# A change to a kernel

A Trainium2 kernel in raw Bass. Each change is traced through the code before it is run; then its result is given, and at the end why.

## The kernel

This version passes the check below. Parts that the changes do not touch are left out, as marked.

~~~python
import concourse.bass as bass
from concourse import mybir
from contextlib import ExitStack
def conv_attn_ssm_moe(nc, x, xT, dw1, pw1, b1, dw2, pw2, b2, gamma, w_zdt, w_xbc, conv_w, conv_b,
                      dt_bias, a_log, d_skip, gnorm_w, norm_w, w_outT, routerT, w1T, w3T, w2T, out):
    fp32, bf16, f32r = mybir.dt.float32, mybir.dt.bfloat16, mybir.dt.float32r
    ALU, ACT, AX = mybir.AluOpType, mybir.ActivationFunctionType, mybir.AxisListType
    P = 128
    TILES = x.shape[0] // P
    NT = 8
    SEQ = NT * P
    C = x.shape[1]
    H, HD, NS = 8, 32, 32
    DI = H * HD
    TAPS = 4
    LAG = 5
    ATANH = [1.0, 0.33333157962211934, 0.20012429465084794, 0.1398064909942622, 0.14087686162896493]
    E, TOP = 8, 2
    HID = w1T.shape[2]
    HC = [(P * k, min(P, HID - P * k)) for k in range(-(-HID // P))]
# ... lines 21 to 26 stand in the diff
    PAD = TOP * TOKENS
    LN_EPS, RMS_EPS, FLT_EPS = 1e-5, 1e-5, 1.1920928955078125e-07
    ctx = ExitStack()
    with ctx:
        def sb(name, shape, dt=fp32):
            return ctx.enter_context(nc.sbuf_tensor(name, shape, dt))
# ... lines 33 to 38 left out
        tri = sb("tri", [P, P])
        ones = sb("ones", [P, P])
# ... lines 41 to 52 left out
        XT, X = sb("XT", [P, SEQ]), sb("X", [P, NT, C])
        QH, QL = sb("QH", [P, SEQ], f32r), sb("QL", [P, SEQ], f32r)
        V = sb("V", [P, NT, C])
# ... lines 56 to 66 left out
        SX = sb("SX", [P, 2, 3, 2 * P])
# ... lines 68 to 85 left out
        SQ, SS = sb("SQ", [P, DI]), sb("SS", [P, 1])
        RY = sb("RY", [P, 2, 2])
        YT = sb("YT", [P, 2, P])
        T2 = sb("T2", [P, TILES, C])
        BN2, MV2 = sb("BN2", [P, NT, 6]), sb("MV2", [P, NT, 2])
        rs2 = sb("rs2", [P, 3, NT])
        XA = sb("XA", [P, TOP, NT, ROW])
        VT = sb("VT", [P, 4 * P])
        rT = sb("rT", [P, 64])
        LG, PB, OHS, SA, PM = (sb(n, [P, NT, E]) for n in ("LG", "PB", "OHS", "SA", "PM"))
# ... lines 96 to 99 left out
        r8 = sb("r8", [P, 6, NT])
        PCT = sb("PCT", [P, 2, NT, E])
        OFF = sb("OFF", [P, NT + 1, E])
        iota8, ebase = sb("iota8", [P, E]), sb("ebase", [P, E])
        TOK = sb("TOK", [P, NT])
        SLF = sb("SLF", [P, TOP, NT])
        SL = sb("SL", [P, TOP, NT], mybir.dt.uint32)
        ZT = sb("ZT", [P, 2 * E, ROW])
        ZI = sb("ZI", [P, E], mybir.dt.uint32)
        pidx = sb("pidx", [P, 1])
# ... lines 110 to 116 stand in the diff
        TBI = sb("TBI", [P, 2, SLOTS + 1], mybir.dt.int32)
        W1, W3 = sb("W1", [P, E * HID]), sb("W3", [P, E * HID])
        W2 = sb("W2", [P, E, len(HC), C])
        GX = sb("GX", [P, GROUP, ROW])
# ... lines 121 to 123 left out
        HT = V[:].rearrange("p t c -> p (t c)")[:, 0:2 * len(HC) * P].rearrange("p (a k t) -> p a k t", a=2, t=P)
        YE = sb("YE", [P, GROUP, C])
        DIX = sb("DIX", [P, GROUP, 1], mybir.dt.uint32)
        GATE = sb("GATE", [P, GROUP, 1])
        xg = nc.dram_tensor("rows_by_expert", [E * REGION + E * P, ROW], fp32, kind="Internal").ap()
        yg = nc.dram_tensor("results_by_choice", [PAD + 2 * E * P, C], fp32, kind="Internal").ap()
        pX, pY = ps("pX", [P, 2 * 512]), ps("pY", [P, 2 * 512])
        pa, pb, pc, pd = (ps(n, [P, 512]) for n in ("pa", "pb", "pc", "pd"))
        S = {}
# ... lines 133 to 136 left out
        def s(name):
            if name not in S:
                S[name] = sem(name)
            return S[name]
        def upto(eng, name, base, c):
            if not isinstance(base, int):
                eng.wait_ge(s(name), base + c)
            elif base + c > 0:
                eng.wait_ge(s(name), min(base + c, TILES))
        def apart(eng):
            eng.sem_inc(s("apart"), 1)
        class Steps:
            def __init__(self, eng, name, base, c, tiles, per_tile):
                self.eng, self.sem, self.n = eng, s(name), 0
                self.start, self.total = base * per_tile + c * per_tile, tiles * per_tile
            def then(self, ins, last=False):
                self.n += 1
                assert self.n < self.total
                if last:
                    ins.then_inc(self.sem, self.total - self.n + 1)
                    self.n = self.total
                else:
                    ins.then_inc(self.sem, 1)
                self.eng.wait_ge(self.sem, self.start + self.n)
        def there(base, c):
            return not isinstance(base, int) or 0 <= base + c < TILES
        block = ctx.enter_context(nc.Block())
        def batches(eng, step):
            for i in range(2 * NT):
                step(i // NT * NT, i % NT)
# ... lines 167 to 173 stand in the diff
        def _(sp):
            def load(dst, src):
                sp.dma_start(dst, src).then_inc(s("loaded"), 16)
            row = lambda v, n: v.rearrange("(a n) -> a n", a=1).broadcast_to([P, n])
            sp.dma_start(XT[:], xT[0:P, :]).then_inc(s("xT_loaded"), 16)
            xtok = x.rearrange("(t p) c -> p t c", p=P)
            for h in range(2):
                half = slice(h * NT // 2, (h + 1) * NT // 2)
                sp.dma_start(X[:, half, :], xtok[:, half, :]).then_inc(s(f"x{h}_loaded"), 16)
# ... lines 183 to 188 left out
            sp.wait_ge(s("zeroed"), 1)
            load(cw[:, 0:2, :], conv_w[0:2 * P, :].rearrange("(m p) k -> p m k", p=P))
            load(cw[0:2 * NS, 2, :], conv_w[2 * P:, :])
            for m in range(3):
                part = conv_b[m * P:min((m + 1) * P, DI + 2 * NS)]
# ... lines 194 to 200 left out
            def load_expert(dst, src):
                sp.dma_start(dst, src).then_inc(s("experts_loaded"), 16)
# ... lines 203 to 206 left out
            def step(base):
                upto(sp, "t_ready", base, NT // 2)
                sp.dma_start(X[:, 0:NT // 2, :], xtok[:, bass.ds(base + NT, NT // 2), :]).then_inc(s("x0_loaded"), 16)
                upto(sp, "projected", base, NT)
                sp.dma_start(XT[:], xT[bass.ds(base * 16 + P, P), :]).then_inc(s("xT_loaded"), 16)
                upto(sp, "t_ready", base, NT)
                sp.dma_start(X[:, NT // 2:, :], xtok[:, bass.ds(base + NT + NT // 2, NT // 2), :]).then_inc(s("x1_loaded"), 16)
            step(0)
            with sp.Fori(NT, TILES - 2 * NT + 1, NT) as base:
# ... lines 216 to 228 stand in the diff
                    sp.wait_ge(s("gxt_ps"), t + j + 1 - GROUP)
                    sp.wait_ge(s("dix_ready"), t + j + 1 - GROUP)
# ... lines 231 to 237 stand in the diff
                sp.wait_ge(s(f"ye{j}_scattered"), 16 // GROUP * SLOTS)
            def y_load(b):
                for c_ in range(TOP):
                    src = yg[bass.ds(b * NT * P + c_ * TOKENS, NT * P), :].rearrange("(t p) c -> p t c", p=P)
                    sp.dma_start(Y01[b % len(Y01)][c_], src).then_inc(s(f"y{b % len(Y01)}_loaded"), 16)
            for b in range(TILES // NT):
                if b >= len(Y01):
                    sp.wait_ge(s("added"), b + 1 - len(Y01))
                y_load(b)
        @block.tensor
        def _(pe):
            mm = nc.tensor.matmul
# ... lines 250 to 257 left out
            def rows_of_x(base, grp):
                upto(pe, "xa_ready", base, 4 * grp - 4)
                upto(pe, "st_ready", base, 2)
                upto(pe, "yo_ready", base, 2)
                if grp:
                    upto(pe, "lg_ready", base, -4)
                for j in range(4):
                    last = nc.tensor.transpose(pd[:, P * j:P * j + P], XA[:, 0, 4 * grp + j, 0:C], ident[:])
                last.then_inc(s("vT_ps"), 4)
            def logits(base, grp):
                upto(pe, "vT_ready", base, 4 * grp - 4)
# ... lines 269 to 274 stand in the diff
                front_a, front_b = i % 2 == 1 and there(base, fa), i % 2 == 0 and there(base, fb)
                decays = i % 2 == 1 and there(base, k)
                par, half = (k // 2) % 2, k % 2
                tk = slice(P * half, P * half + P)
# ... lines 279 to 298 left out
                if front_b:
                    upto(pe, "xnT_ready", base, fb + 2)
                    upto(pe, "t2_ready", base, e)
                    mm(pb[:, 0:DI + H], XNT[:, 0:P], wz[:], start=True, stop=True).then_inc(s("z_ps"), 1)
                    upto(pe, "st_ready", base, k)
                    upto(pe, "yo_ready", base, k)
                    mm(pd[:, 0:DI + H], XNT[:, P:2 * P], wz[:], start=True, stop=True).then_inc(s("z_ps"), 1)
# ... lines 306 to 392 left out
                if front_a:
# ... lines 394 to 399 left out
                    mm(pY[:, 0:256], wx[:, 2 * P:3 * P], XNT[:], start=True, stop=True).then_inc(s("xbc2_ps"), 2)
                if there(base, k):
# ... lines 402 to 407 left out
                    if i == 7 and there(base, -NT):
                        upto(pe, "lg_ready", base, 0)
                    if k % NT != 0:
                        mm(pd[:, 0:DI], CTP[:, par, tk], ST[:], start=True, stop=True)
                    last = mm(pd[:, DI:2 * DI], BNAT[:], XW[:], start=k % NT == 0, stop=True, skip_group_check=True)
                    last.then_inc(s("state_ps"), 1)
# ... lines 414 to 422 stand in the diff
                    mm(pc[:, 0:64], tri[:], AD[:], start=True, stop=True, skip_group_check=True)
                    mm(pc[:, 64:128], ones[:], AD[:], start=True, stop=True, skip_group_check=True).then_inc(s("cum_ps"), 2)
            pe.wait_ge(s("q_setup"), 1)
            pe.wait_ge(s("xT_loaded"), 16)
            project_q()
# ... lines 428 to 434 stand in the diff
                nc.tensor.transpose(pa[:, 0:P], GX[:, j, 0:C], ident[:]).then_inc(s("gxt_ps"), 1)
            def experts_of(t):
                packed = pe.value_load(TBI[0:1, 1, bass.ds(t, 1)], min_val=0, max_val=E ** DIGITS - 1)
                return [packed // E ** j % E for j in range(DIGITS)]
            def hidden(n, par, expert, between):
                pe.wait_ge(s("gxt_ready"), n)
                cols = bass.ds(expert * HID, HID)
                mm(pX[:, 512 * par:512 * par + HID], GXT[:, par, :], W1[:, cols], start=True, stop=True).then_inc(s("h1_ps"), 1)
                between()
                mm(pY[:, 512 * par:512 * par + HID], GXT[:, par, :], W3[:, cols], start=True, stop=True).then_inc(s("h3_ps"), 1)
            def hidden_T(n, par):
                pe.wait_ge(s("hh_ready"), n)
                if not (isinstance(n, int) and n == 1):
                    pe.wait_ge(s("hT_ready"), n - 1)
                for k, (h0, hn) in enumerate(HC):
                    last = nc.tensor.transpose(pc[0:hn, P * k:P * k + P], HH[:, par, h0:h0 + hn], ident[:])
# ... lines 451 to 460 stand in the diff
                for j in range(GROUP):
                    def between():
                        if not (isinstance(t, int) and t + j == SLOTS - 1):
                            x_T(t, j + 1)
                        if not (isinstance(t, int) and t + j == 0):
                            hidden_T(t + j, (j - 1) % 2)
# ... lines 467 to 475 stand in the diff
            result(SLOTS - 1, 0, experts[0])
            hidden_T(SLOTS, 1)
            result(SLOTS, 1, experts[1])
        @block.scalar
        def _(act):
            A = nc.scalar.activation
# ... lines 482 to 489 left out
            def step(base, i):
# ... lines 491 to 495 left out
                if decays:
                    upto(act, "cum1", base, k + 2)
                    A(ECUM[:, kpar], CT[:, 0:16].rearrange("p (a b) -> p a b", a=2), ACT.Exp)
                    A(ETOT[:, kpar], CT[:, 64:80].rearrange("p (a b) -> p a b", a=2), ACT.Exp).then_inc(s("ecum_ready"), 2)
                    upto(act, "sx_ready", base, k + 2)
                    A(CTP[0:NS, kpar, :], SX[NS:2 * NS, kpar, 2, :], ACT.Copy).then_inc(s("bc_ready"), 2)
                    upto(act, "dec_in", base, k + 2)
                    A(DEC[:, kpar], R1b[:], ACT.Exp).then_inc(s("dec_exp"), 2)
                if there(base, o):
                    upto(act, "pT_ps", base, o + 1)
                    upto(act, "o_ps", base, o)
                    A(PT[:], pY[:], ACT.Copy).then_inc(s("pt_act"), 1)
                if decays:
                    upto(act, "ct3_ps", base, k + 2)
                    A(CT3[0:48, kpar, :], pb[:, :].bitcast(bf16)[0:48, 0:P], ACT.Copy)
                    A(NCT3[0:48, kpar, :], pb[:, :].bitcast(bf16)[0:48, 0:P], ACT.Copy, scale=-1.0).then_inc(s("ct3_ready"), 2)
# ... lines 512 to 532 left out
                if there(base, i):
# ... lines 534 to 536 left out
                    A(PR[:], pX[:], ACT.Exp, bias=NM[:, i:i + 1], accum_out=RS[:, i:i + 1]).then_inc(s("exp_ready"), 1)
                if there(base, e):
                    upto(act, "yg_ready", base, e + 1)
                    upto(act, "sst_ready", base, e)
                    A(SQ[:], YG[:], ACT.Square, accum_out=SS[:]).then_inc(s("ss_ready"), 1)
                    upto(act, "yT_ps", base, e + 1)
                    A(YT[:].rearrange("p a b -> p (a b)"), pb[:, 0:DI], ACT.Copy).then_inc(s("yT_ready"), 1)
                if front_a:
                    upto(act, "xnT_ps", base, fa + 2)
                    A(XNT[:], pc[:, 0:2 * P], ACT.Copy).then_inc(s("xnT_ready"), 2)
                if there(base, k):
                    upto(act, "d_ps", base, k + 1)
                    A(ED[:].rearrange("p h t -> p (h t)"), pY[:], ACT.Exp).then_inc(s("expD_ready"), 1)
# ... lines 550 to 553 left out
                if i == 7 and there(base, -NT):
                    rows_of_x(base, 1)
                    upto(act, "xa_ready", base, 0)
                    A(XA[:, 1, :, 0:C], XA[:, 0, :, 0:C], ACT.Copy).then_inc(s("xa_copied"), NT)
# ... lines 558 to 561 left out
                if front_a:
                    fo = (fa % NT) * P + TAPS - 1
                    upto(act, "xbc01_ps", base, fa + 2)
                    A(XBC[:, 0:2, fo:fo + 256], pc[:].rearrange("p (m t) -> p m t", m=2), ACT.Copy).then_inc(s("xbc01_evac"), 2)
                    upto(act, "xbc2_ps", base, fa + 2)
                    A(XBC[:, 2, fo:fo + 256], pY[:, 0:256], ACT.Copy).then_inc(s("xbc2_evac"), 2)
                    upto(act, "xbc2_evac", base, fa + 2)
                    upto(act, "sx_ready", base, fa)
                    for m in range(3):
                        last = A(CV[:, m, :], XBC[:, m, fo:fo + 256], ACT.Identity, bias=cb[:, m:m + 1], scale=cw[:, m, 3:4])
                        if m == 1:
                            last.then_inc(s("cv01_evac"), 2)
                    last.then_inc(s("cv_evac"), 2)
                if i == 6 and there(base, -NT):
# ... lines 576 to 585 stand in the diff
                    A(V[:].rearrange("p j c -> p (j c)"), pX[:], ACT.Copy).then_inc(s("v_copied"), NT)
                if front_b:
                    upto(act, "conv_ready", base, fb + 2)
                    upto(act, "sx_ready", base, fb)
# ... lines 590 to 595 stand in the diff
                A(VT[:], pd[:], ACT.Copy).then_inc(s("vT_ready"), 4)
            act.wait_ge(s("qps"), NT)
            take_q()
            act.wait_ge(s("loaded"), 16 * NLOAD)
            A(hrow[:, 1, :], hrow[:, 1, :], ACT.Exp).then_inc(s("a_exp"), 1)
            batches(act, step)
            def rows_T(n, par):
                act.wait_ge(s("gxt_ps"), n)
                A(GXT[:, par, :], pa[:, 0:P], ACT.Copy).then_inc(s("gxt_ready"), 1)
            def silu(n, par):
                act.wait_ge(s("h1_ps"), n)
                A(SH[:, par, :], pX[:, 512 * par:512 * par + HID], ACT.Silu).then_inc(s("silu_ready"), 1)
            def gate(t, j):
                n = t + j + 1
                act.wait_ge(s("y_ps"), n)
# ... lines 611 to 617 stand in the diff
                        rows_T(t + j + 2, (j + 1) % 2)
                    silu(t + j + 1, j % 2)
                    if j >= 2:
# ... lines 621 to 630 stand in the diff
                gate(SLOTS - GROUP, GROUP - j)
            for b in range(TILES // NT):
                tiles = slice(b * NT, b * NT + NT)
                act.wait_ge(s("added"), b + 1)
                act.dma_start(out.rearrange("(t p) c -> p t c", p=P)[:, tiles, :], T2[:, tiles, :]).then_inc(s("stored"), 16)
            act.wait_ge(s("stored"), 16 * (TILES // NT))
        @block.gpsimd
        def _(pool):
# ... lines 639 to 660 left out
            g.memset(EXPERT[:], 0.0).then_inc(s("iotas"), 1)
            g.memset(ZT[:], 0.0).then_inc(s("zt_ready"), 1)
# ... lines 663 to 667 left out
            g.iota(TB[:, 0, 0:2 * E], [[P, 2 * E]], base=PAD, channel_multiplier=1, **lazy).then_inc(s("iotas"), 1)
            pool.wait_ge(s("iotas"), 2)
            pool.wait_ge(s("zt_ready"), 1)
            g.tensor_copy(ZT[:, :, C + 1], TB[:, 0, 0:2 * E]).then_inc(s("zt_ready"), 1)
            g.tensor_scalar(ebase[:], iota8[:], float(REGION), -1.0, ALU.mult, ALU.add).then_inc(s("iotas"), 1)
            def norm_for_experts(base):
                upto(pool, "mv2_ready", base, 0)
                steps = Steps(pool, "norm2_steps", base, -NT, NT, 1)
# ... lines 676 to 680 left out
                g.tensor_scalar(rs2[:, 2, :], rs2[:, 0, :], -1.0, 1.0, ALU.mult, ALU.mult).then_inc(s("rstd2_ready"), NT)
            def step(base, i):
                o, k, e = i - 1, i - LAG, i - LAG - 1
                fn = i - 2
                par, half = (k // 2) % 2, k % 2
                if there(base, k):
                    b3 = lambda t: t[:, par, half, :, None].broadcast_to([P, H, HD])
                    v3 = lambda t: t[:, 0:DI].rearrange("p (h d) -> p h d", h=H)
                    if k % NT != 0:
                        upto(pool, "st_ready", base, k)
                        upto(pool, "ecum_ready", base, k + 1)
                        g.tensor_tensor(v3(STE)[0:NS], v3(ST)[0:NS], ETOT[0:NS, par, half, :, None].broadcast_to([NS, H, HD]), ALU.mult).then_inc(s("ste_ready"), 1)
# ... lines 693 to 705 left out
                if there(base, e):
# ... lines 707 to 709 left out
                    g.tensor_scalar(RY[:, 0, 0:1], SS[:], 1.0 / DI, RMS_EPS, ALU.mult, ALU.add).then_inc(s("sst_ready"), 1)
# ... lines 711 to 715 left out
                if 3 <= i <= 5 and there(base, -2 * NT):
                    if i == 3:
                        upto(pool, "slots_ready", base, -NT)
                        upto(pool, "xb_ready", base, -NT)
# ... lines 720 to 726 stand in the diff
                    mean, var = MV[:, fn % NT:fn % NT + 2, 0], MV[:, fn % NT:fn % NT + 2, 1]
                    upto(pool, "mv_ready", base, fn + 2)
                    steps = Steps(pool, "norm_steps", base, fn, 2, 2)
                    upto(pool, "tr_ready", base, fn)
                    apart(pool)
# ... lines 732 to 734 left out
                    steps.then(g.tensor_tensor(st[:, 4, 0:4], st[:, 0, 0:4], mhalf[:, 0:1].broadcast_to([P, 4]), ALU.pow), True)
                    apart(pool)
                    g.tensor_scalar(st[:, 6, 0:2], st[:, 4, 0:2], 1.0, 1.0, ALU.mult, ALU.add)
                    g.tensor_tensor(st[:, 5, 0:4].rearrange("p (a b) -> p a b", a=2), st[:, 4, 0:4].rearrange("p (a b) -> p a b", a=2),
                                    st[:, 2, None, 0:2].broadcast_to([P, 2, 2]), ALU.mult).then_inc(s("norm_ready"), 2)
# ... lines 740 to 754 stand in the diff
        def _(dve):
            v = nc.vector
            tt, ts, stt = v.tensor_tensor, v.tensor_scalar, v.scalar_tensor_tensor
# ... lines 758 to 762 left out
            def route_a(base):
                bc = lambda a: a[:, :, None].broadcast_to([P, NT, E])
                steps = Steps(dve, "route_a_steps", base, -2 * NT, NT, 4)
                then = steps.then
                v.tensor_copy(XA[:, 0, :, C + 1], TOK[:])
                ts(XA[:, 1, :, C + 1], TOK[:], float(TOKENS), None, ALU.add)
                upto(dve, "pexp_ready", base, -NT)
                then(v.tensor_reduce(r8[:, 1, :], PB[:], AX.X, ALU.add))
# ... lines 771 to 801 stand in the diff
                for c_ in range(TOP):
# ... lines 803 to 808 stand in the diff
                front_a, front_b = i % 2 == 1 and there(base, fa), i % 2 == 0 and there(base, fb)
                decays = i % 2 == 1 and there(base, k)
                par, half = (k // 2) % 2, k % 2
                fpar = (fb // 2) % 2
                b3 = lambda t: t[:, par, half, :, None].broadcast_to([P, H, HD])
# ... lines 814 to 819 left out
                if decays:
                    upto(dve, "th_ready", base, k + 2)
                    stt(SX[:, par].rearrange("p a b -> p (a b)"), TH[:].rearrange("p a b -> p (a b)"), 1.0, CV[:].rearrange("p a b -> p (a b)"), ALU.add, ALU.mult).then_inc(s("sx_ready"), 2)
# ... lines 823 to 825 left out
                    tt(R1b[:], p3(64), CUM, ALU.subtract).then_inc(s("dec_in"), 2)
                    upto(dve, "cum2", base, k + 2)
                    tt(R1[:], CUM, C3[:, 0], ALU.subtract).then_inc(s("cum3"), 2)
# ... lines 829 to 831 left out
                    tt(C3[:, 2], R1[:], C3[:, 1], ALU.subtract).then_inc(s("c3_ready"), 2)
# ... lines 833 to 839 left out
                if there(base, i):
                    upto(dve, "s_ready", base, i + 1)
                    v.tensor_reduce(NM[:, i:i + 1], pX[:], AX.X, ALU.max, negate=True).then_inc(s("nm_ready"), 1)
                if front_b:
                    for j in range(2):
                        bank = (pb, pd)[j]
                        upto(dve, "tz_ready", base, fb + j + 1)
                        stt(SZ[:, fpar, j, :], TZ[:, j, :], 1.0, bank[:, 0:DI], ALU.add, ALU.mult).then_inc(s("sz_ready"), 1)
                        tt(dts[:, 0, j, :], bank[:, DI:DI + H], hrow[:, 0, :], ALU.add).then_inc(s("u_ready"), 1)
                    upto(dve, "u_ready", base, fb + 2)
                    stt(dts[:, 1], dts[:, 0], -1.0, dts[:, 0], ALU.mult, ALU.min).then_inc(s("nau_ready"), 2)
                    ts(dts[:, 3], dts[:, 0], 0.0, None, ALU.max)
                    upto(dve, "conv_tap2", base, fb + 2)
                    steps = Steps(dve, "softplus_steps", base, fb, 2, 8)
                    upto(dve, "enau_ready", base, fb + 2)
                    ts(dts[:, 4], dts[:, 2], 2.0, None, ALU.add).then_inc(s("e2_ready"), 2)
# ... lines 856 to 869 left out
                if there(base, k):
# ... lines 871 to 873 left out
                    tt(v3(XDT[:, k % 2, :]), v3(pa), b3(DT), ALU.mult).then_inc(s("xdt_ready"), 1)
                if front_b:
                    steps.then(tt(dts[:, 6], dts[:, 5], dts[:, 5], ALU.mult))
# ... lines 877 to 885 stand in the diff
                    steps.then(stt(dts[:, 8], dts[:, 7], ATANH[3], dts[:, 6], ALU.add, ALU.mult))
                    conv(1, 1)
                    steps.then(stt(dts[:, 7], dts[:, 8], ATANH[2], dts[:, 6], ALU.add, ALU.mult))
                    conv(1, 2).then_inc(s("conv_tap1"), 2)
                    steps.then(stt(dts[:, 8], dts[:, 7], ATANH[1], dts[:, 6], ALU.add, ALU.mult))
# ... lines 891 to 895 left out
                if there(base, o):
                    upto(dve, "rcp_ready", base, o + 1)
                    ts(RG[:, o % NT:o % NT + 1], RG[:, o % NT:o % NT + 1], pcol[:, 4:5], None, ALU.mult).then_inc(s("rg_ready"), 1)
                if front_b:
                    upto(dve, "cum_ps", base, fb)
                    stt(AD[:, 0:16].rearrange("p (a b) -> p a b", a=2), DT[:, fpar], -1.0, hrow[:, 1:2, :].broadcast_to([P, 2, H]), ALU.mult, ALU.mult).then_inc(s("ad_ready"), 2)
                if there(base, k):
# ... lines 903 to 905 left out
                    tt(M[:], ED[:], GT[:, None, :].broadcast_to([P, H, P]), ALU.mult).then_inc(s("m_ready"), 1)
                if there(base, o):
# ... lines 908 to 914 left out
                    stt(TA[:, o % NT, :], pa[:, 0:C], RG[:, o % NT:o % NT + 1], X[:, o % NT, :], ALU.mult, ALU.add).then_inc(s("t_ready"), 1)
                if there(base, e):
# ... lines 917 to 920 left out
                    stt(t2, pb[:, 0:C], RY[:, 1, 0:1], TR[:, e % NT, :], ALU.mult, ALU.add).then_inc(s("t2_ready"), 1)
# ... lines 922 to 942 left out
                if front_b:
                    upto(dve, "cum_ps", base, fb + 2)
                    upto(dve, "dec_exp", base, fb)
                    v.tensor_copy(CT[:], pc[:, 0:P]).then_inc(s("cum1"), 2)
                if i == 2 and there(base, -2 * NT):
                    upto(dve, "places_ps", base, -NT)
                    v.tensor_copy(PCT[:].rearrange("p m a b -> p (m a b)"), pc[:, P:2 * P]).then_inc(s("places_read"), NT)
                if there(base, k) and k % NT != 0:
                    upto(dve, "state_ps", base, k + 1)
                    upto(dve, "y2_ready", base, k)
                    tt(v3(YO), v3(pd), b3(ECUM), ALU.mult).then_inc(s("yo_ready"), 1)
# ... lines 954 to 959 left out
                if there(base, k):
                    if k % NT != 0:
                        upto(dve, "ste_ready", base, k + 1)
                        tt(ST[0:NS, :], STE[0:NS, :], pd[0:NS, DI:2 * DI], ALU.add).then_inc(s("st_ready"), 1)
                    else:
                        upto(dve, "state_ps", base, k + 1)
# ... lines 966 to 975 stand in the diff
            dve.wait_ge(s("q_loaded"), 16 * 5)
            ts(pw1s[:], pw1s[:], pcol[:, 0:1], None, ALU.mult)
            ts(pw2s[:], pw2s[:], pcol[:, 1:2], None, ALU.mult).then_inc(s("q_setup"), 1)
# ... lines 979 to 987 left out
            ts(cb[:], cb[:], 0.5, None, ALU.mult)
            for m in range(2):
                last = ts(wo[:, m, :], wo[:, m, :], gw[:, m:m + 1], None, ALU.mult)
            for m in range(2):
# ... lines 992 to 1028 stand in the diff
                tt(HH[:, par, :], SH[:, par, :], pY[:, 512 * par:512 * par + HID], ALU.mult).then_inc(s("hh_ready"), 1)
            def turned(n, par):
                dve.wait_ge(s("hT_ps"), n)
                v.tensor_copy(HT[:, par].rearrange("p k t -> p (k t)"), pc[:, 0:P * len(HC)]).then_inc(s("hT_ready"), 1)
            def take_gates(t, j):
# ... lines 1034 to 1037 left out
                v.tensor_copy(GATE[:, j, :], GX[:, j, C:C + 1]).then_inc(s("dix_ready"), 1)
            def group(t):
                for j in range(GROUP):
                    if not (isinstance(t, int) and t + j == 0):
# ... lines 1042 to 1049 stand in the diff
            for b in range(TILES // NT):
                dve.wait_ge(s(f"y{b % len(Y01)}_loaded"), 16 * TOP * (b // len(Y01) + 1))
                tiles = T2[:, b * NT:b * NT + NT, :]
                tt(Y01[b % len(Y01)][0], Y01[b % len(Y01)][0], Y01[b % len(Y01)][1], ALU.add).then_inc(s("y_added"), 1)
                dve.wait_ge(s("y_added"), b + 1)
                tt(tiles, tiles, Y01[b % len(Y01)][0], ALU.add).then_inc(s("added"), 1)
# ... lines 1056 to 1092 left out
~~~

## The check

Each version is built for the chip and then run in the instruction-level simulator with its race detector on. The run must end, and the outputs must be finite and agree with the reference within bounds. A version can fail by a data race, a semaphore race, a deadlock, NaN or inf, wrong values, a read of memory that it has not written, or a refusal by the build. The simulator fills memory that was never written with NaN and refuses most reads of bytes that still belong to an earlier tile.

## Change 1, to the kernel above

~~~diff
--- before.py
+++ after.py
@@ -21,6 +21,9 @@
     TOKENS = TILES * P
     REGION = TOKENS + P
     SLOTS = TOP * TILES + E
+    EARLY = TILES - 2 * NT
+    FULL = TOP * EARLY - E
+    LATE = 44
     ROW = C + 2
     GROUP = 4
     DIGITS = GROUP + 2
@@ -110,7 +113,8 @@
         NTE, CTE = sb("NTE", [P, E]), sb("CTE", [P, E])
         NTI = sb("NTI", [P, E], mybir.dt.int32)
         itile = sb("itile", [P, SLOTS])
-        GE = SX[:].rearrange("p a m t -> p (a m t)")[:, 0:SLOTS * E].rearrange("p (t e) -> p t e", e=E)
+        GE = sb("GE", [P, FULL, E])
+        PRE = sb("PRE", [P, E + 1])
         TB = sb("TB", [P, 3, SLOTS])
         EXPERT = sb("EXPERT", [P, SLOTS + DIGITS])
         DIGS = sb("DIGS", [P, SLOTS + 1])
@@ -167,7 +171,7 @@
             with eng.Fori(2 * NT, TILES - 2 * NT + 1, NT) as base:
                 for i in range(NT):
                     step(base, i)
-            for i in range(3 * NT - 1):
+            for i in range(2 * NT - 2):
                 step(TILES - NT + i // NT * NT, i % NT)
         NLOAD = 2 + 3 + 2 + 3 + 3 + 2 + 1 + 1
         @block.sync
@@ -216,13 +220,8 @@
                 step(base)
             sp.wait_ge(s("zt_ready"), 2)
             sp.dma_start(xg[E * REGION:, :].rearrange("(t p) c -> p t c", p=P), ZT[:, E:, :]).then_inc(s("filled_up"), 16)
-            sp.wait_ge(s("zi_ready"), 1)
-            for x_ in range(E):
-                row = sp.value_load(ZI[0:1, x_:x_ + 1], min_val=x_ * REGION, max_val=x_ * REGION + TOKENS)
-                sp.dma_start(xg[bass.ds(row, P), :], ZT[:, x_, :]).then_inc(s("filled_up"), 16)
-            sp.wait_ge(s("table_ready"), 1)
-            sp.wait_ge(s("scattered"), 16 * TOP * TILES)
-            sp.wait_ge(s("filled_up"), 16 * (E + 1))
+            sp.wait_ge(s("table0_ready"), 1)
+            sp.wait_ge(s("scattered"), 16 * TOP * EARLY)
             def fetch(t, j):
                 row = sp.value_load(TBI[0:1, 0, bass.ds(t + j, 1)], min_val=0, max_val=E * REGION + (E - 1) * P)
                 if not (isinstance(t, int) and t == 0):
@@ -231,7 +230,17 @@
                 sp.dma_start(GX[:, j, :], xg[bass.ds(row, P), :]).then_inc(s(f"gx{j}_loaded"), 16)
             for j in range(GROUP):
                 fetch(0, j)
-            with sp.Fori(GROUP, SLOTS - GROUP + 1, GROUP) as t:
+            with sp.Fori(GROUP, FULL - GROUP + 1, GROUP) as t:
+                for j in range(GROUP):
+                    fetch(t, j)
+            sp.wait_ge(s("zi_ready"), 1)
+            for x_ in range(E):
+                row = sp.value_load(ZI[0:1, x_:x_ + 1], min_val=x_ * REGION, max_val=x_ * REGION + TOKENS)
+                sp.dma_start(xg[bass.ds(row, P), :], ZT[:, x_, :]).then_inc(s("filled_up"), 16)
+            sp.wait_ge(s("table1_ready"), 1)
+            sp.wait_ge(s("scattered_late"), 16 * TOP * (TILES - EARLY))
+            sp.wait_ge(s("filled_up"), 16 * (E + 1))
+            with sp.Fori(FULL, SLOTS - GROUP + 1, GROUP) as t:
                 for j in range(GROUP):
                     fetch(t, j)
             for j in range(GROUP):
@@ -269,6 +278,22 @@
                 for j in range(4):
                     last = mm(pd[:, 64 * j:64 * j + 64], VT[:, P * j:P * j + P], rT[:], start=True, stop=True, skip_group_check=True)
                 last.then_inc(s("logits_ps"), 4)
+            def places(bank):
+                for m, l in enumerate((tri, ones)):
+                    last = mm(bank[:, 128 + 64 * m:192 + 64 * m], l[:], OHS[:].rearrange("p a b -> p (a b)"), start=True, stop=True, skip_group_check=True)
+                last.then_inc(s("places_ps"), NT)
+            def late(n):
+                if n == 3:
+                    rows_of_x(TILES, 0)
+                if n == 4:
+                    logits(TILES, 0)
+                if n == 6:
+                    rows_of_x(TILES, 1)
+                if n == 7:
+                    logits(TILES, 1)
+                if n == 15:
+                    pe.wait_ge(s("onehot_ready"), TILES)
+                    places(pd)
             def step(base, i):
                 o, k, e = i - 1, i - LAG, i - LAG - 1
                 fa, fb = i - 3, i - 4
@@ -414,9 +439,7 @@
                 if i == 2 and there(base, -2 * NT):
                     upto(pe, "onehot_ready", base, -NT)
                     upto(pe, "y2_ready", base, e + 1)
-                    for m, l in enumerate((tri, ones)):
-                        last = mm(pc[:, 128 + 64 * m:192 + 64 * m], l[:], OHS[:].rearrange("p a b -> p (a b)"), start=True, stop=True, skip_group_check=True)
-                    last.then_inc(s("places_ps"), NT)
+                    places(pc)
                 if front_b:
                     upto(pe, "ad_ready", base, fb + 2)
                     upto(pe, "y2_ready", base, e + 1)
@@ -428,7 +451,7 @@
             pe.wait_ge(s("consts"), 1)
             batches(pe, step)
             pe.wait_ge(s("experts_loaded"), 16 * 5)
-            pe.wait_ge(s("table_ready"), 1)
+            pe.wait_ge(s("table0_ready"), 1)
             def x_T(t, j):
                 j, t = j % GROUP, t + j // GROUP * GROUP
                 pe.wait_ge(s(f"gx{j}_loaded"), t * 4 + 16)
@@ -451,10 +474,10 @@
                 last.then_inc(s("hT_ps"), 1)
             def result(n, par, expert):
                 pe.wait_ge(s("hT_ready"), n)
-                if not isinstance(n, int) or n > 2:
-                    pe.wait_ge(s("ye_ready"), n - 2)
+                if not isinstance(n, int) or n > 1:
+                    pe.wait_ge(s("ye_ready"), n - 1)
                 for k, (h0, hn) in enumerate(HC):
-                    last = mm((pd, pb)[par][:, 0:C], HT[0:hn, par, k, :], W2[0:hn, bass.ds(expert, 1), k, :], start=k == 0, stop=k == len(HC) - 1)
+                    last = mm(pb[:, 0:C], HT[0:hn, par, k, :], W2[0:hn, bass.ds(expert, 1), k, :], start=k == 0, stop=k == len(HC) - 1)
                 last.then_inc(s("y_ps"), 1)
             def group(t):
                 experts = experts_of(t)
@@ -467,9 +490,15 @@
                     hidden(t + j + 1, j % 2, experts[2 + j], between)
                     if not (isinstance(t, int) and t + j < 2):
                         result(t + j - 1, j % 2, experts[j])
+                    if isinstance(t, int) and t < LATE:
+                        late(t + j)
             x_T(0, 0)
-            group(0)
-            with pe.Fori(GROUP, SLOTS - 2 * GROUP + 1, GROUP) as t:
+            for t in range(0, LATE, GROUP):
+                group(t)
+            with pe.Fori(LATE, FULL - GROUP + 1, GROUP) as t:
+                group(t)
+            pe.wait_ge(s("table1_ready"), 1)
+            with pe.Fori(FULL, SLOTS - 2 * GROUP + 1, GROUP) as t:
                 group(t)
             group(SLOTS - GROUP)
             experts = experts_of(SLOTS)
@@ -576,10 +605,7 @@
                     upto(act, "rstd2_ready", base, 0)
                     if not (isinstance(base, int) and base == NT):
                         act.wait_ge(s("scattered"), base * (16 * TOP) - 16 * TOP * NT)
-                    for j in range(NT):
-                        last = A(XA[:, 0, j, 0:C], T2[:, bass.ds(base - NT + j, 1), :].rearrange("p a c -> p (a c)"), ACT.Identity, bias=rs2[:, 2, j:j + 1], scale=rs2[:, 1, j:j + 1])
-                        if j % 4 == 3:
-                            last.then_inc(s("xa_ready"), 4)
+                    normed(base, range(NT))
                 if i == 0 and there(base, 0):
                     upto(act, "projected", base, NT)
                     upto(act, "o_ps", base, 0)
@@ -590,6 +616,26 @@
                     A(TH[:], CV[:], ACT.Tanh).then_inc(s("th_ready"), 2)
                 if i == 0 and there(base, -2 * NT):
                     upto(act, "lsub_ready", base, -NT)
+                    A(PB[:], LG[:], ACT.Exp).then_inc(s("pexp_ready"), NT)
+            def normed(base, tiles):
+                for j in tiles:
+                    last = A(XA[:, 0, j, 0:C], T2[:, bass.ds(base - NT + j, 1), :].rearrange("p a c -> p (a c)"), ACT.Identity, bias=rs2[:, 2, j:j + 1], scale=rs2[:, 1, j:j + 1])
+                    if j % 4 == 3:
+                        last.then_inc(s("xa_ready"), 4)
+            def late(n):
+                if n == 0:
+                    act.wait_ge(s("rstd2_ready"), TILES)
+                    act.wait_ge(s("scattered_late"), 16 * TOP * NT)
+                if n < 4:
+                    normed(TILES, range(2 * n, 2 * n + 2))
+                if n == 3:
+                    rows_of_x(TILES, 0)
+                if n == 6:
+                    rows_of_x(TILES, 1)
+                if n == 8:
+                    A(XA[:, 1, :, 0:C], XA[:, 0, :, 0:C], ACT.Copy).then_inc(s("xa_copied"), NT)
+                if n == 9:
+                    act.wait_ge(s("lsub_ready"), TILES)
                     A(PB[:], LG[:], ACT.Exp).then_inc(s("pexp_ready"), NT)
             def rows_of_x(base, grp):
                 upto(act, "vT_ps", base, 4 * grp - 4)
@@ -611,7 +657,7 @@
                 act.wait_ge(s("dix_ready"), n)
                 if not (isinstance(t, int) and t == 0):
                     act.wait_ge(s(f"ye{j}_scattered"), t * 4)
-                A(YE[:, j, :], (pd, pb)[j % 2][:, 0:C], ACT.Copy, scale=GATE[:, j, 0:1]).then_inc(s("ye_ready"), 1)
+                A(YE[:, j, :], pb[:, 0:C], ACT.Copy, scale=GATE[:, j, 0:1]).then_inc(s("ye_ready"), 1)
             def group(t):
                 for j in range(GROUP):
                     if not (isinstance(t, int) and t + j == SLOTS - 1):
@@ -621,10 +667,15 @@
                         gate(t, j - 2)
                     elif not (isinstance(t, int) and t == 0):
                         gate(t - GROUP, GROUP + j - 2)
+                    if isinstance(t, int) and t < LATE:
+                        late(t + j)
+            act.wait_ge(s("ss_ready"), TILES)
+            act.wait_ge(s("sst_ready"), TILES)
             A(SS[:], SS[:], ACT.Silu)
             rows_T(1, 0)
-            group(0)
-            with act.Fori(GROUP, SLOTS - 2 * GROUP + 1, GROUP) as t:
+            for t in range(0, LATE, GROUP):
+                group(t)
+            with act.Fori(LATE, SLOTS - 2 * GROUP + 1, GROUP) as t:
                 group(t)
             group(SLOTS - GROUP)
             for j in (2, 1):
@@ -720,7 +771,7 @@
                         upto(pool, "xa_copied", base, -NT)
                         apart(pool)
                     for j in range((0, 6, 10)[i - 3], (6, 10, 16)[i - 3]):
-                        scatter_rows(j)
+                        scatter_rows(j, "scattered_late" if isinstance(base, int) and base == TILES else "scattered")
                 if i == 5 and there(base, -NT) and not last_norm:
                     norm_for_experts(base)
                 if i % 2 == 0 and there(base, fn):
@@ -740,15 +791,27 @@
                 if i == 0 and there(base, 0):
                     upto(pool, "v_copied", base, NT)
                     g.tensor_tensor(V[:], V[:], b2b[:, None, :].broadcast_to([P, NT, C]), ALU.add).then_inc(s("v_ready"), NT)
-            def scatter_rows(j):
-                g.indirect_dma_start(xg, bass.IndirectOffsetOnAxis(ap=SL[:, j // NT, j % NT:j % NT + 1], axis=0), XA[:, j // NT, j % NT, :], None).then_inc(s("scattered"), 16)
+            def scatter_rows(j, done="scattered"):
+                g.indirect_dma_start(xg, bass.IndirectOffsetOnAxis(ap=SL[:, j // NT, j % NT:j % NT + 1], axis=0), XA[:, j // NT, j % NT, :], None).then_inc(s(done), 16)
             pool.wait_ge(s("loaded"), 16 * NLOAD)
             batches(pool, step)
             def put(t, j):
                 pool.wait_ge(s("ye_ready"), t + j + 1)
                 apart(pool)
                 g.indirect_dma_start(yg, bass.IndirectOffsetOnAxis(ap=DIX[:, j, :], axis=0), YE[:, j, :], None).then_inc(s(f"ye{j}_scattered"), 16)
-            with pool.Fori(0, SLOTS - GROUP + 1, GROUP) as t:
+            def late(n):
+                if n == 20:
+                    pool.wait_ge(s("slots_ready"), TILES)
+                    pool.wait_ge(s("xb_ready"), TILES)
+                    pool.wait_ge(s("xa_copied"), TILES)
+                    apart(pool)
+                if 20 <= n and n % 4 != 3 and 3 * (n // 4) - 15 + n % 4 < TOP * NT:
+                    scatter_rows(3 * (n // 4) - 15 + n % 4, "scattered_late")
+            for t in range(0, LATE, GROUP):
+                for j in range(GROUP):
+                    put(t, j)
+                    late(t + j)
+            with pool.Fori(LATE, SLOTS - GROUP + 1, GROUP) as t:
                 for j in range(GROUP):
                     put(t, j)
         @block.vector
@@ -771,31 +834,37 @@
                 then(v.reciprocal(r8[:, 2, :], r8[:, 1, :]))
                 then(ts(TOK[:], TOK[:], float(NT * P), None, ALU.add))
                 then(tt(PB[:], PB[:], bc(r8[:, 2, :]), ALU.mult))
+                yield
                 apart(dve)
                 for j in range(NT):
                     last = v.max(M8[:, j, :], PB[:, j, :])
                 then(last)
+                yield
                 apart(dve)
                 for j in range(NT):
                     last = v.max_index(IX[:, j, :], M8[:, j, :], PB[:, j, :])
                 then(last)
+                yield
                 then(tt(r8[:, 3, :], M8[:, :, 0], M8[:, :, 1], ALU.add))
                 then(ts(r8[:, 4, :], r8[:, 3, :], 1e-9, None, ALU.add))
                 then(v.reciprocal(r8[:, 5, :], r8[:, 4, :]))
                 for c_ in range(TOP):
                     last = tt(XA[:, c_, :, C], M8[:, :, c_], r8[:, 5, :], ALU.mult)
                 last.then_inc(s("xb_ready"), NT)
+                yield
                 then(v.tensor_copy(IXF[:], IX[:, :, 0:TOP]))
                 for c_ in range(TOP):
                     last = tt(OH[:, c_], iota8[:, None, :].broadcast_to([P, NT, E]), bc(IXF[:, :, c_]), ALU.is_equal)
                 then(last, True)
                 tt(OHS[:], OH[:, 0], OH[:, 1], ALU.add).then_inc(s("onehot_ready"), NT)
+                yield
             def route_b(base):
                 steps = Steps(dve, "route_b_steps", base, -2 * NT, NT, 4)
                 then = steps.then
                 upto(dve, "places_read", base, -NT)
                 for j in range(NT):
                     then(tt(OFF[:, j + 1, :], OFF[:, j, :], PCT[:, 1, j, :], ALU.add))
+                yield
                 then(tt(SA[:], PCT[:, 0], OFF[:, 0:NT, :], ALU.add))
                 then(v.tensor_copy(OFF[:, 0, :], OFF[:, NT, :]))
                 then(tt(SA[:], SA[:], ebase[:, None, :].broadcast_to([P, NT, E]), ALU.add))
@@ -803,6 +872,7 @@
                     then(tt(PM[:], OH[:, c_], SA[:], ALU.mult))
                     then(v.tensor_reduce(SLF[:, c_, :], PM[:], AX.X, ALU.add), c_ == TOP - 1)
                 v.tensor_copy(SL[:], SLF[:]).then_inc(s("slots_ready"), NT)
+                yield
             def step(base, i):
                 o, k, e = i - 1, i - LAG, i - LAG - 1
                 fa, fb = i - 3, i - 4
@@ -877,9 +947,11 @@
                 if i == 7 and there(base, -NT):
                     take_logits(base, 0)
                 if i == 1 and there(base, -2 * NT):
-                    route_a(base)
+                    for _ in route_a(base):
+                        pass
                 if i == 3 and there(base, -2 * NT):
-                    route_b(base)
+                    for _ in route_b(base):
+                        pass
                 if front_b:
                     steps.then(ts(dts[:, 7], dts[:, 6], ATANH[4], None, ALU.mult))
                     conv(1, 0)
@@ -966,10 +1038,14 @@
                         v.tensor_copy(ST[0:NS, :], pd[0:NS, DI:2 * DI]).then_inc(s("st_ready"), 1)
                         v.nop().then_inc(s("yo_ready"), 1)
                 if i == 7 and there(base, -NT):
-                    upto(dve, "lg_ready", base, 0)
-                    v.tensor_reduce(r8[:, 0, :], LG[:], AX.X, ALU.max).then_inc(s("lmax_ready"), NT)
-                    upto(dve, "lmax_ready", base, 0)
-                    tt(LG[:], LG[:], r8[:, 0, :, None].broadcast_to([P, NT, E]), ALU.subtract).then_inc(s("lsub_ready"), NT)
+                    subtract_max(base)
+                if isinstance(base, int) and TILES - NT <= base and 4 <= i + base - (TILES - NT) < 12:
+                    next(first_table)
+            def subtract_max(base):
+                upto(dve, "lg_ready", base, 0)
+                v.tensor_reduce(r8[:, 0, :], LG[:], AX.X, ALU.max).then_inc(s("lmax_ready"), NT)
+                upto(dve, "lmax_ready", base, 0)
+                tt(LG[:], LG[:], r8[:, 0, :, None].broadcast_to([P, NT, E]), ALU.subtract).then_inc(s("lsub_ready"), NT)
             def take_logits(base, grp):
                 upto(dve, "logits_ps", base, 4 * grp - 4)
                 v.tensor_copy(LG[:, 4 * grp:4 * grp + 4, :], pd[:, 0:256].rearrange("p (j w) -> p j w", j=4)[:, :, 0:E]).then_inc(s("lg_ready"), 4)
@@ -992,37 +1068,81 @@
                 last = tt(diagD[:, m, :].rearrange("p (h d) -> p h d", d=HD), ident[:].rearrange("p (h d) -> p h d", d=HD),
                           hrow[:, 2, 4 * m:4 * m + 4, None].broadcast_to([P, 4, HD]), ALU.mult)
             last.then_inc(s("setup"), 1)
+            def table(part):
+                n, first = (FULL, SLOTS - FULL)[part], FULL * part
+                here = slice(first, first + n)
+                steps = Steps(dve, f"table{part}_steps", 0, 0, 1, 64)
+                then = steps.then
+                runs = OFF[:, 0, :]
+                if part == 0:
+                    dve.wait_ge(s("iotas"), 3)
+                dve.wait_ge(s("slots_ready"), TILES if part else EARLY)
+                if part:
+                    then(tt(NTE[:], runs, ebase[:], ALU.add))
+                    then(ts(NTE[:], NTE[:], pidx[:, 0:1], 1.0, ALU.add, ALU.add))
+                    v.tensor_copy(ZI[:], NTE[:]).then_inc(s("zi_ready"), 1)
+                    dve.wait_ge(s("zi_ready"), 1)
+                then(ts(NTE[:], runs, 1.0 / P, ((P - 1) / P if part else 0.0) - 63.5 / P, ALU.mult, ALU.add))
+                then(v.tensor_copy(NTI[:], NTE[:]))
+                then(v.tensor_copy(NTE[:], NTI[:]))
+                if part:
+                    then(tt(CTE[:], NTE[:], PRE[:, 0:E], ALU.subtract))
+                else:
+                    then(v.tensor_copy(CTE[:], NTE[:]))
+                yield
+                for x_ in range(1, E):
+                    then(tt(CTE[:, x_:x_ + 1], CTE[:, x_ - 1:x_], CTE[:, x_:x_ + 1], ALU.add))
+                if part:
+                    then(tt(NTE[:], NTE[:], PRE[:, 1:E + 1], ALU.subtract))
+                else:
+                    then(ts(CTE[:], CTE[:], float(FULL), None, ALU.min))
+                    v.memset(PRE[:, E:], 0.0)
+                    v.tensor_copy(PRE[:, 0:1], CTE[:, 0:1])
+                    then(tt(PRE[:, 1:E], CTE[:, 1:E], CTE[:, 0:E - 1], ALU.subtract))
+                    then(v.tensor_copy(NTE[:], PRE[:, 0:E]))
+                yield
+                by = lambda a: a[:, None, :].broadcast_to([P, n, E])
+                then(tt(GE[:, 0:n], itile[:, 0:n, None].broadcast_to([P, n, E]), by(CTE), ALU.is_ge))
+                yield
+                then(v.tensor_reduce(TB[:, 0, here], GE[:, 0:n], AX.X, ALU.add))
+                yield
+                then(tt(GE[:, 0:n], GE[:, 0:n], by(NTE), ALU.mult))
+                yield
+                then(v.tensor_reduce(TB[:, 1, here], GE[:, 0:n], AX.X, ALU.add))
+                yield
+                then(tt(TB[:, 1, here], itile[:, 0:n], TB[:, 1, here], ALU.subtract))
+                if part:
+                    then(ts(TB[:, 1, here], TB[:, 1, here], PRE[:, 0:1], float(P), ALU.add, ALU.mult))
+                else:
+                    then(ts(TB[:, 1, here], TB[:, 1, here], float(P), None, ALU.mult))
+                then(stt(TB[:, 2, here], TB[:, 0, here], float(REGION), TB[:, 1, here], ALU.mult, ALU.add))
+                then(ts(EXPERT[:, 2 + first:2 + first + n], TB[:, 0, here], float(E - 1), None, ALU.min))
+                yield
+                m = n + 1 if part else n - GROUP + 1
+                then(v.tensor_copy(DIGS[:, first:first + m], EXPERT[:, DIGITS - 1 + first:DIGITS - 1 + first + m]))
+                for j in range(DIGITS - 2, -1, -1):
+                    then(stt(DIGS[:, first:first + m], DIGS[:, first:first + m], float(E), EXPERT[:, j + first:j + first + m], ALU.mult, ALU.add))
+                v.tensor_copy(TBI[:, 0, here], TB[:, 2, here])
+                v.tensor_copy(TBI[:, 1, first:first + m], DIGS[:, first:first + m]).then_inc(s(f"table{part}_ready"), 1)
+                yield
+            last_a, last_b, first_table, last_table = route_a(TILES + NT), route_b(TILES + NT), table(0), table(1)
             batches(dve, step)
-            steps = Steps(dve, "table_steps", 0, 0, 1, 64)
-            then = steps.then
-            runs = OFF[:, 0, :]
-            dve.wait_ge(s("iotas"), 3)
-            dve.wait_ge(s("route_b_steps"), 4 * TILES)
-            dve.wait_ge(s("slots_ready"), TILES)
-            then(tt(NTE[:], runs, ebase[:], ALU.add))
-            then(ts(NTE[:], NTE[:], pidx[:, 0:1], 1.0, ALU.add, ALU.add))
-            v.tensor_copy(ZI[:], NTE[:]).then_inc(s("zi_ready"), 1)
-            dve.wait_ge(s("zi_ready"), 1)
-            then(ts(NTE[:], runs, 1.0 / P, (P - 1) / P - 63.5 / P, ALU.mult, ALU.add))
-            then(v.tensor_copy(NTI[:], NTE[:]))
-            then(v.tensor_copy(NTE[:], NTI[:]))
-            then(v.tensor_copy(CTE[:, 0:1], NTE[:, 0:1]))
-            for x_ in range(1, E):
-                then(tt(CTE[:, x_:x_ + 1], CTE[:, x_ - 1:x_], NTE[:, x_:x_ + 1], ALU.add))
-            by = lambda a: a[:, None, :].broadcast_to([P, SLOTS, E])
-            then(tt(GE[:], itile[:, :, None].broadcast_to([P, SLOTS, E]), by(CTE), ALU.is_ge))
-            then(v.tensor_reduce(TB[:, 0, :], GE[:], AX.X, ALU.add))
-            then(tt(GE[:], GE[:], by(NTE), ALU.mult))
-            then(v.tensor_reduce(TB[:, 1, :], GE[:], AX.X, ALU.add))
-            then(tt(TB[:, 1, :], itile[:], TB[:, 1, :], ALU.subtract))
-            then(ts(TB[:, 1, :], TB[:, 1, :], float(P), None, ALU.mult))
-            then(stt(TB[:, 2, :], TB[:, 0, :], float(REGION), TB[:, 1, :], ALU.mult, ALU.add))
-            then(ts(EXPERT[:, 2:2 + SLOTS], TB[:, 0, :], float(E - 1), None, ALU.min))
-            then(v.tensor_copy(DIGS[:], EXPERT[:, DIGITS - 1:DIGITS + SLOTS]))
-            for j in range(DIGITS - 2, -1, -1):
-                then(stt(DIGS[:], DIGS[:], float(E), EXPERT[:, j:j + SLOTS + 1], ALU.mult, ALU.add))
-            v.tensor_copy(TBI[:, 0, 0:SLOTS], TB[:, 2, :])
-            v.tensor_copy(TBI[:, 1, :], DIGS[:]).then_inc(s("table_ready"), 1)
+            def late(n):
+                if n == 4:
+                    take_logits(TILES, 0)
+                if n == 7:
+                    take_logits(TILES, 1)
+                if n == 8:
+                    subtract_max(TILES)
+                if 10 <= n < 15:
+                    next(last_a)
+                if n == 16:
+                    dve.wait_ge(s("places_ps"), TILES)
+                    v.tensor_copy(PCT[:].rearrange("p m a b -> p (m a b)"), pd[:, P:2 * P]).then_inc(s("places_read"), NT)
+                if 17 <= n < 19:
+                    next(last_b)
+                if 20 <= n < 28:
+                    next(last_table)
             def gated(n, par):
                 dve.wait_ge(s("silu_ready"), n)
                 dve.wait_ge(s("h3_ps"), n)
@@ -1042,8 +1162,11 @@
                         turned(t + j, (j - 1) % 2)
                     gated(t + j + 1, j % 2)
                     take_gates(t, j)
-            group(0)
-            with dve.Fori(GROUP, SLOTS - 2 * GROUP + 1, GROUP) as t:
+                    if isinstance(t, int) and t < LATE:
+                        late(t + j)
+            for t in range(0, LATE, GROUP):
+                group(t)
+            with dve.Fori(LATE, SLOTS - 2 * GROUP + 1, GROUP) as t:
                 group(t)
             group(SLOTS - GROUP)
             turned(SLOTS, 1)
~~~

### Trace

1. The hunks, in order.
 - Constants: `EARLY = TILES-16`, `FULL = 2*EARLY-8`, `LATE = 44`.
 - `GE` gets its own buffer `[P, FULL, E]`; `PRE` is new.
 - The batch tail shrinks from 23 to 14 steps.
 - SP: `fetch` starts on `table0_ready` and `scattered`; the fills, `table1_ready` and `scattered_late` are awaited after slot FULL.
 - PE: `places(bank)` and `late(n)` on `pd`; `result` uses only `pb`; loops are split at LATE and FULL.
 - ACT: `normed`, `late`, `gate` from `pb`, waits before the `SS` Silu.
 - Pool: a named scatter semaphore and late scatters.
 - DVE: `route_a` and `route_b` become generators; `table(part)` and `late` are added.

2. Sizes. `TILES` is not printed. The old `SLOTS * E` inside 1536 floats of `SX` gives TILES at most 92. Part 1 needs 48 <= FULL, so TILES >= 44. With 64: EARLY 48, FULL 88, SLOTS 136. All loop bounds are multiples of 4. `GE` adds 2816 bytes per partition and `PRE` 36; the whole SBUF total cannot be formed from the printed lines.

3. Tail steps. 14 steps run base 56 with i 0..7 and base 64 with i 0..5. The last e is i-6, so base 64, i 5 gives e = 63: the whole token pipeline is covered. Dropped are base 64 i 6,7 and base 72 i 0..6, that is xa, logits, softmax, routing, places and scatter for tiles 56..63. Each must reappear in `late`. The printed norm at i 5 is guarded by `not last_norm`, whose definition is in lines left out; ACT waits for `rstd2_ready` 64, which Pool must raise by i 5.

4. Do the generators take the right number of trips? `route_a` has 5 yields and is called for n 10..14. `route_b` has 2 and is called at 17, 18. `table` has 8: `first_table` covers 4..11 and `last_table` covers 20..27. All reach the end.

5. Which counts does table 0 see? `route_b(56)` at i 3 finishes tiles 40..47, so `slots_ready` is 48 = EARLY. The first chunk, at i 4, reads `OFF[:,0]`. The next `route_b`, at base 64 i 3, changes it only after this read. The removed `route_b_steps` wait is covered: the SL copy carrying `slots_ready` follows those thens.

6. Are there always 88 full tiles? 48 token tiles give 96 tiles of rows. Eight remainders, each below one tile, leave more than 88 full ones, so at least 96-7 = 89. Rounding: runs = 128k+r gives k + r/128 - 0.496, between k-0.496 and k+0.496, so k results. `min(FULL)` on the prefix sums clamps to 88, and `PRE` holds the tiles taken per expert.

7. Part 1 adds only `PRE[:, 0:1]` for every expert; is that wrong? NTE was changed to N_x - PRE_(x+1). The sum over x<e is ΣN_x - (PRE_1+..+PRE_e). Slot minus that plus PRE_0 is slot - Σ(N_x-PRE_x) + PRE_e, the needed tile. `PRE[:, E:]` = 0 makes e = E give leftovers 0..7 in the zero area: ΣN is between 128 and 135 against 136 slots. The algebra holds.

8. Packed digits. Part 0 has m = 85: it reads EXPERT up to 5+85 = 90 = 2+88, all written. Group 84 loads `TBI[84]`, slots 82..87. Columns 85..87 are never loaded. Part 1 writes 88..136, reading EXPERT below 142 = SLOTS+6. PE waits `table1_ready` before group 88. Steps in part 1 number 28, under 64.

9. Scatter counts. `scattered` ends at 16\*2\*48: base 56 handles tiles 40..47. At base == TILES the name changes, giving 256 for 48..55, then 256 more; SP waits 512. ACT at n 0 waits 256, and the second set is issued only after `xa_copied`, so no later increment can fill that wait. In Pool `late`, n = 20,21,22,24,... gives 0,1,2,3..., and n = 40 gives 15: all 16 fall before 44.

10. Can early fetches race the late scatters and fills in `xg`? Early tiles lie wholly under the count after 48 tiles; late rows start at that count, and the fills start at the final count. The fetched bytes are disjoint from both. Fills ran beside scatters before too, with runtime addresses.

11. Deadlock by hand.
 - ACT n 1 and 3 raise `xa_ready` to 60 and 64. PE n 3 needs 60, and `vT_ps` 60 releases ACT n 3. PE n 4 logits needs `vT_ready` 60; DVE n 4 takes them.
 - PE n 6 needs `lg_ready` 60. ACT n 6 raises `vT_ready` to 64, PE n 7 computes, DVE n 7 takes. DVE n 8 raises lsub, ACT n 9 raises pexp, DVE runs 10..14.
 - PE n 15 needs onehot from DVE n 14. DVE reaches it after `gated(15)`, whose h3 came in PE iteration 14. DVE n 16 needs `places_ps` from PE n 15; PE iteration 15 needs only `hh_ready` 15, `hT_ready` 14 and `ye_ready` 13.
 - Pool n 20 needs slots from DVE n 18 and copies from ACT n 8. Nothing before it needs Pool beyond `put(19)`.
 - SP's fetch of 88 waits for table 1, made by DVE n 27 while fetched slots last to 87.
 No cycle.

12. Single result bank: `result(n)` waits `ye_ready` n-1. At iteration n PE runs result(n-1), needing n-2; ACT made it at iteration n-1 with gate index n-3. At the end, result(136) waits 135, which gate index 134 gives after `y_ps` 135. No stall for ever.

13. `pd` banks. The Trainium skill's PSUM page says two engines on one bank and quadrant collide, so accesses need full ordering. Transposes follow st/yo at 64. Logits follow `vT_ready`, after the ACT read. Group 1 transposes follow `lg_ready` 60, after the DVE read. `places(pd)` follows onehot, after the last logits read; the PCT copy waits `places_ps`. Experts no longer touch `pd`. The first `pb` result waits `hT_ready`, and DVE reaches it after its last `t2` read.

14. Buffer reuse. `XA[..., C+1]` is written at n 10 ahead of the pexp wait: is the old scatter finished? DVE already waited for logits at n 4, which follow xa, which follow `scattered_late` 256. The same chain covers `SL`. `VT` is rewritten only after PE's `vT_ps`, behind earlier logits. `TBI` parts are in disjoint columns. The Silu over `SS` gained waits on `ss_ready` and `sst_ready`. Lines 121 to 123 (the buffers beside `GX`) are left out and not judged.

15. Weighing. No printed line fails. The riskiest new access is the early read of `xg` beside late scatters; `FULL = TOP * EARLY - E` with the clamp keeps it under the early counts, and SP's wait for `16 * TOP * EARLY` closes the data side. What remains open is SBUF space and the unseen aliases. The forecast is a pass.

Verdict before the run: it passes the check (chance of passing: 75 in 100).

### Result

The version passed the check. It also gave the right result on a Trainium2 chip.

## Why change 1 passed

A near version failed with a data race:

~~~text
RaceCondition: Single-core race (core 0)
READ(SS) without proper synchronization with prior op WRITE(SS) which is Activation instruction #1201, but this READ is only synchronized with Activation instructions through #1200.
Prior Instruction I-7741 : ACT Activation wait:S[sst_ready]>=63 out=[dt.float32@SQ_set:[[256, 128], [1, 256]], dt.float32@SS_set:[[1, 128], [1, 1]]] in=[dt.float32@YG_set:[[256, 128], [1, 256]], 0, 1, 0] func=ActivationFunctionType.Square  update:S[ss_ready]++1
Current Instruction I-7744 : ACT Activation out=[dt.float32@SS_set:[[1, 128], [1, 1]]] in=[dt.float32@SS_set:[[1, 128], [1, 1]], 0, 1, 0] func=ActivationFunctionType.Silu 
~~~

From that version to this one:

~~~diff
--- before.py
+++ after.py
@@ -670,4 +670,6 @@
                     if isinstance(t, int) and t < LATE:
                         late(t + j)
+            act.wait_ge(s("ss_ready"), TILES)
+            act.wait_ge(s("sst_ready"), TILES)
             A(SS[:], SS[:], ACT.Silu)
             rows_T(1, 0)
~~~

The weak place is `A(SS[:], SS[:], ACT.Silu)`. The tail of `batches` now ends at base 64, i 5, where e is 63. There ACT issues the last `ACT.Square` with `accum_out=SS[:]`, and almost at once the Silu reads and writes the same `SS`. Program order on ACT does not make that accumulator value visible. The Trainium skill's page "VectorE: DVE Perf Modes" reports a ScalarE accumulator output read stale, without a semaphore, when the next op takes it as its `scale` operand.

`act.wait_ge(s("ss_ready"), TILES)` orders the read after the Square. `act.wait_ge(s("sst_ready"), TILES)` orders the Silu's write after Pool's last read of `SS` in the `RY` tensor_scalar.

The near version lacks both lines. Its message names the pair: I-7741, the Square waiting `sst_ready` >= 63 and raising `ss_ready`, and I-7744, the Silu, synchronized only through #1200 while the write is #1201. The second overlap, with Pool's read, is not in the message and was not run alone.

Before the change, nine more steps ran first. At base 64, i 6, ACT waited for `rstd2_ready` at 64, which likely covered both through Pool's `RY`, `t2` and `mv2_ready`; some of that chain is left out. That wait now sits in `late(0)`, after the Silu.

The trace in hindsight. The forecast was right. Step 14 met the deciding place, but said only that the Silu "gained waits on `ss_ready` and `sst_ready`". It did not say that they order the accumulator write and Pool's read, nor that the shortened tail removed the older cover.

Step 11 is false in "PE iteration 15 needs only `hh_ready` 15, `hT_ready` 14 and `ye_ready` 13". `hidden(16)` also waits for `gxt_ready` 16, and `x_T` for its loaded `GX` slot. ACT supplies `gxt_ready` 16 in its iteration 14, so no cycle follows.

Step 1 says that SP's late waits come "after slot FULL"; they stand before the fetch of slot FULL, after slot FULL-1, as step 11 has it. Step 2 assumed 64 for `TILES`; `sst_ready` >= 63 at the last Square agrees. The pass settles the SBUF space and the left-out aliases for this version. Step 3 rested on the unprinted `last_norm`.

To carry over. When a pipeline's tail is shortened or its last stages are moved later, list the waits that go with the removed steps, and check that the next instruction on the same engine touching an accumulator output is ordered after its write and, if it overwrites that output, also after the other engine's last read.
